# A change to a kernel

A Trainium2 kernel in raw Bass. Each change is traced through the code before it is run; then its result is given, and at the end why.

## The inputs

From the reference program:

~~~python
kernel_name = 'mk_macaron_d2_jaxref_r8_d2c130'
~~~

The reference program's inputs, by name, type and shape:

~~~text
L0_attn_x: float32 [8, 512, 128]
L0_attn_W_in: float32 [400, 128]
L0_attn_conv_w: float32 [384, 4]
L0_attn_conv_b: float32 [384]
L0_attn_A_param: float32 [16]
L0_attn_dt_bias: float32 [16]
L0_attn_W_out: float32 [128, 128]
L0_ffn_w_gate: float32 [8, 128]
L0_ffn_W1: float32 [8, 128, 512]
L0_ffn_b1: float32 [8, 512]
L0_ffn_W2: float32 [8, 512, 128]
L0_ffn_b2: float32 [8, 128]
L1_attn_W_q: float32 [128, 128]
L1_attn_W_k: float32 [128, 128]
L1_attn_W_v: float32 [128, 128]
L1_ffn_wqkv: float32 [2, 128, 1536]
L1_ffn_q_scale: float32 [2, 64]
L1_ffn_k_scale: float32 [2, 64]
L1_ffn_wo: float32 [2, 512, 128]
L1_ffn_ln_g: float32 [2, 128]
L1_ffn_ln_b: float32 [2, 128]
L1_ffn_w1: float32 [2, 128, 682]
L1_ffn_b1: float32 [2, 682]
L1_ffn_w2: float32 [2, 341, 128]
L1_ffn_b2: float32 [2, 128]
~~~

## The kernel

This version passes the check below. Parts that the changes do not touch are left out, as marked.

~~~python
import math
from contextlib import ExitStack
import numpy as np
import concourse.bass as bass
from concourse import mybir
F32 = mybir.dt.float32
F32R = mybir.dt.float32r
BF16 = mybir.dt.bfloat16
ALU = mybir.AluOpType
ACT = mybir.ActivationFunctionType
AX = mybir.AxisListType
P = 128
NB = 8
T = 512
TT = T // P
NE = 8
HC = 4
# ... lines 18 to 26 left out
MC = 3
# ... lines 28 to 30 left out
TOP = 2
HALVES = 2
NH_SEQ = NB // HALVES
CAP = NH_SEQ * T
GROUP = 4
HTILE = 40
NTILE = HALVES * HTILE
RING = 4
AFTER = RING * GROUP
NTAB = NTILE + AFTER
# ... lines 41 to 48 stand in the diff
    (wh, wl), (xh, xl) = w, x
    pe.matmul(out, wh, xh, start=start, stop=False)
    pe.matmul(out, wl, xh, start=False, stop=False)
    return pe.matmul(out, wh, xl, start=False, stop=stop)
START = 1
class Phase(ExitStack):
    def __init__(self, nc):
        super().__init__()
        self.nc, self.sems, self.from_zero = nc, [], []
        self.callback(self.clear)
    def sem(self, name):
        self.sems.append(self.nc.alloc_semaphore(name=name))
        return self.sems[-1]
    def zero_sem(self, name):
        self.from_zero.append(self.nc.alloc_semaphore(name=name))
        return self.from_zero[-1]
    def block(self):
        engines = (self.nc.tensor, self.nc.scalar, self.nc.vector, self.nc.gpsimd)
        for i, s in enumerate(self.sems):
            engines[i % len(engines)].sem_inc(s, START)
# ... lines 69 to 75 stand in the diff
    pass
# ... lines 77 to 86 left out
def load_phase(nc, m, w, x_in, consts, x_sorted):
    with Phase(nc) as c:
# ... lines 89 to 91 left out
        raw_low = c.enter_context(nc.sbuf_tensor("raw_low", [P, P], F32))
        low_in, blanked, spare_out = c.sem("low_in"), c.sem("blanked"), c.sem("spare_out")
        parts = [slice(e, e + PART) for e in range(0, NE, PART)]
        w1_in = [c.sem(f"w1_in{i}") for i in range(len(parts))]
        w2_in = [c.sem(f"w2_in{i}") for i in range(len(parts))]
        rest_in, steps = c.sem("moe_rest_in"), c.sem("moe_split_steps")
        xin = c.enter_context(nc.sbuf_tensor("x_tokens", [P, NB * TT, P], F32))
        consts_in = c.sem("consts_in")
        x_tokens_in = c.sem("x_tokens_in")
        turned = c.sem("x_turned")
        stored = c.sem("x_stored")
        made = c.sem("load_made")
        block = c.enter_context(nc.Block())
        @block.sync
        def _(sp):
# ... lines 107 to 112 stand in the diff
            sp.dma_start(m.steps[:], consts["steps"]).then_inc(rest_in, 16)
# ... lines 114 to 126 stand in the diff
            for i, e in enumerate(parts):
                pool.dma_start(raw1[:, e, :], consts["L0_ffn_W1"][e].rearrange("e d h -> d e h")).then_inc(w1_in[i], 16)
                for k in range(e.start, e.stop):
                    pool.dma_start(raw2[:, k, :, :], consts["L0_ffn_W2"][k].rearrange("(k p) d -> p k d", p=P)).then_inc(w2_in[i], 16)
        @block.vector
# ... lines 132 to 137 stand in the diff
            for i, e in enumerate(parts):
                dve.wait_ge(w1_in[i], 16)
                n = split_weights(dve, [(raw1[:, e], w.w1h[:, e], w.w1l[:, e])], steps, n)
                dve.wait_ge(w2_in[i], 16 * PART)
                n = split_weights(dve, [(raw2[:, e], w.w2[:, e, :, 0], w.w2[:, e, :, 1])], steps, n)
            dve.memset(m.ones_bf[:], 1.0)
            dve.wait_ge(low_in, 16)
            dve.tensor_copy(m.low_bf[:], raw_low[:])
        @block.tensor
        def _(pe):
            pe.wait_ge(consts_in, 32)
            pe.wait_ge(x_tokens_in, 16)
            for b in range(NB):
                if b >= 2:
                    pe.wait_ge(stored, b - 1)
                for t in range(TT):
                    tr = pe.transpose(m.ps[:, b % 2, t * P:(t + 1) * P], xin[:, b * TT + t, :], m.ident[:])
                tr.then_inc(turned, 1)
        @block.scalar
        def _(act):
            for b in range(NB):
                act.wait_ge(turned, b + 1)
                act.activation(m.x[:, b * T:(b + 1) * T], m.ps[:, b % 2, :], ACT.Copy).then_inc(stored, 1)
def store_phase(nc, m, out):
    with Phase(nc) as c:
# ... lines 163 to 166 left out
        block = c.enter_context(nc.Block())
        dst = out.rearrange("b (t p) d -> p (b t) d", p=P)
        @block.tensor
        def _(pe):
            for b in range(NB):
                if b >= 2:
                    pe.wait_ge(ready, b - 1)
                for t in range(TT):
                    col = b * T + t * P
                    tr = pe.transpose(m.ps[:, b % 2, t * P:(t + 1) * P], m.x[:, col:col + P], m.ident[:])
                tr.then_inc(turned, 1)
        @block.scalar
        def _(act):
            for b in range(NB):
                act.wait_ge(turned, b + 1)
                act.activation(xout[:, b * TT:(b + 1) * TT, :].rearrange("p t d -> p (t d)"),
                               m.ps[:, b % 2, :], ACT.Copy).then_inc(ready, 1)
        @block.sync
        def _(sp):
            for b in range(NB):
                sp.wait_ge(ready, b + 1)
                sp.dma_start(dst[:, b * TT:(b + 1) * TT, :], xout[:, b * TT:(b + 1) * TT, :]).then_inc(written, 16)
            sp.wait_ge(written, 16 * NB)
# ... lines 190 to 192 left out
        sb = lambda n: c.enter_context(nc.sbuf_tensor(f"{name}_{n}", [P, T], F32))
        self.xs, self.sq, self.rstd, self.out = sb("xs"), sb("sq"), sb("rstd"), sb("xn")
        sem = lambda n: c.sem(f"{name}_{n}")
# ... lines 196 to 202 left out
    def take(self, eng, n, src, b, after=None):
# ... lines 204 to 235 left out
def held(nc, engine, table, lo, n, top):
# ... lines 237 to 243 stand in the diff
        name = f"moe{app}d"
        sb = lambda n, s, d=F32: c.enter_context(nc.sbuf_tensor(f"{name}_{n}", s, d))
        sem = lambda n: c.sem(f"{name}_{n}")
# ... lines 247 to 249 left out
        gate, rank, pos = sb("gate", [P, TT, NE]), sb("rank", [P, TT, NE]), sb("pos", [P, TT, NE])
# ... lines 251 to 255 left out
        prior, ends = sb("prior", [P, NE, NE]), sb("ends", [P, NE])
# ... lines 257 to 263 stand in the diff
        @block.tensor
        def _(pe):
            def tokens(n):
# ... lines 267 to 272 left out
                if n >= 2:
                    pe.wait_ge(xt_kept, START + n - 1)
                for t in range(TT):
                    tr = pe.transpose(m.ps[:, XB[n % 2], t * P:(t + 1) * P], xn[:, n % 2, t * P:(t + 1) * P], m.ident[:])
                tr.then_inc(xt_turned, 1)
# ... lines 278 to 298 left out
        def _(act):
            act.preload_act_table_set(EXP_LN)
            for b in range(NB + 2):
                if b < NB:
                    lns[b % WAYS].square(act, b // WAYS)
                if 1 <= b <= NB:
                    lns[(b - 1) % WAYS].scale(act, (b - 1) // WAYS)
                if b >= 2:
                    n = b - 2
# ... lines 308 to 315 stand in the diff
            def step(ins_, wait=True):
# ... lines 317 to 354 left out
            def table(h):
                one, size = slice(0, 1), HTILE + (AFTER if h == HALVES - 1 else 0)
                tile_no = m.steps[one, CAP // P:CAP // P + size]
                dve.tensor_copy(tails[:, h, :], base[one]).then_inc(tailed, 1)
# ... lines 359 to 375 left out
                lo = h * HTILE + GROUP
# ... lines 377 to 382 stand in the diff
            for b in range(NB + 3):
# ... lines 384 to 389 left out
                if b >= 3:
                    positions(b - 3)
                    if (b - 3) % NH_SEQ == NH_SEQ - 1:
                        h = (b - 3) // NH_SEQ
                        table(h)
                        if h + 1 < HALVES:
                            step(dve.tensor_copy(base[:], m.base0[:, h + 1, :]))
                if 2 <= b <= NB + 1:
# ... lines 398 to 403 stand in the diff
                for t in range(TT):
# ... lines 405 to 426 stand in the diff
    with Phase(nc) as c:
# ... lines 428 to 441 stand in the diff
        y_out = [sem(f"y_out{i}") for i in range(ROUND)]
        block = c.block()
        @block.tensor
        def _(pe):
            def turn_x(i, k):
# ... lines 447 to 453 stand in the diff
                    pe.wait_ge(split, START + RING * i + q // GROUP + 1)
# ... lines 455 to 460 left out
            def turn_g(i, q):
                pe.wait_ge(gelued, START + ROUND * i + q + 1)
                pe.wait_ge(gl_done, START + ROUND * i + q - 1)
                for k in range(HC):
                    tr = pe.transpose(m.ps[:, GB[q % 2], k * P:(k + 1) * P], g[:, q % 2, k, :], m.ident[:])
                tr.then_inc(g_turned, 1)
            def down(i, q, e):
                pe.wait_ge(gl_done, START + ROUND * i + q + 1)
                pe.wait_ge(y_done, START + ROUND * i + q - 1)
                bank = m.ps[:, YB[q % 2], :]
                flat = w.w2[:].rearrange("p e k s d -> p (e k s d)")
                for k in range(HC):
                    at = lambda n: flat[:, bass.ds(e * (HC * 2 * P) + k * 2 * P, n)]
# ... lines 474 to 476 left out
            def round_of(i, first=False):
                es = held(nc, mybir.EngineType.PE, route.owner, ROUND * i, ROUND + GROUP, NE - 1)
                for q in range(ROUND):
                    up(i, q, es[q + GROUP])
                    if q % GROUP == 1:
                        turn_x(i, q // GROUP + 1)
                    if q >= 2 or not first:
                        turn_g(i, q - 2)
                    if q >= 3 or not first:
                        down(i, q - 3, es[q - 3 + GROUP])
# ... lines 487 to 490 left out
            es = held(nc, mybir.EngineType.PE, route.owner, NTILE, GROUP, NE - 1)
# ... lines 492 to 497 left out
        def _(act):
# ... lines 499 to 505 left out
            def upper(i, q):
                act.wait_ge(g_turned, START + ROUND * i + q + 1)
                act.wait_ge(down_done, START + ROUND * i + q - 1)
                act.activation(gh[:, q % 2, :, :].rearrange("p k d -> p (k d)"), m.ps[:, GB[q % 2], :],
                               ACT.Copy).then_inc(gh_done, 1)
            def round_of(i, first=False):
                for q in range(ROUND):
                    if q % GROUP == 1:
                        keep_x(i, q // GROUP + 1)
                    if q >= 2 or not first:
                        upper(i, q - 2)
                    gelu(i, q)
# ... lines 518 to 523 left out
            upper(NR - 1, ROUND - 1)
        @block.vector
# ... lines 526 to 531 stand in the diff
                dve.wait_ge(up_done, START + ROUND * i + q + 1)
                dve.wait_ge(gelued, START + ROUND * i + q - 1)
                dve.tensor_tensor(pre[:, q % 2, :], m.ps[:, UB[q % 2], :], w.b1[:, bass.ds(e * T, T)], ALU.add).then_inc(biased, 1)
            def lower(i, q):
                dve.wait_ge(gh_done, START + ROUND * i + q + 1)
                dve.tensor_tensor(gl[:, q % 2, :, :].rearrange("p k d -> p (k d)"), m.ps[:, GB[q % 2], :],
                                  gh[:, q % 2, :, :].rearrange("p k d -> p (k d)"), ALU.subtract).then_inc(gl_done, 1)
            def keep_y(i, q, e):
                dve.wait_ge(down_done, START + ROUND * i + q + 1)
                dve.wait_ge(y_out[q % ROUND], START + 16 * (i + q // ROUND))
                dve.tensor_tensor(y[:, q % ROUND, :], m.ps[:, YB[q % 2], :P], w.b2[:, bass.ds(e * P, P)], ALU.add).then_inc(y_copied, 1)
                dve.wait_ge(y_copied, START + ROUND * i + q + 1)
                dve.tensor_tensor(y[:, q % ROUND, :], m.ps[:, YB[q % 2], P:2 * P], y[:, q % ROUND, :], ALU.add).then_inc(y_done, 1)
            def round_of(i, first=False):
                es = held(nc, mybir.EngineType.DVE, route.owner, ROUND * i, ROUND + GROUP, NE - 1)
                for q in range(ROUND):
                    if q >= 4 or not first:
                        keep_y(i, q - 4, es[q])
                    bias(i, q, es[q + GROUP])
                    if q % GROUP == 1:
                        keep_x(i, q // GROUP + 1)
                    if q >= 2 or not first:
                        lower(i, q - 2)
            keep_x(0, 0)
            round_of(0, first=True)
            with dve.Fori(0, NR - 1) as b:
                round_of(b + 1)
            es = held(nc, mybir.EngineType.DVE, route.owner, NTILE, GROUP, NE - 1)
            keep_y(NR - 1, ROUND - 4, es[0])
            lower(NR - 1, ROUND - 2)
            keep_y(NR - 1, ROUND - 3, es[1])
            lower(NR - 1, ROUND - 1)
            keep_y(NR - 1, ROUND - 2, es[2])
# ... lines 565 to 636 stand in the diff
                dve.wait_ge(turned, START + n + 1)
# ... lines 638 to 645 stand in the diff
                    dve.tensor_scalar(acc[:, n % 2, t, :], route.yg[:, n, 0, t, :], route.share[:, n, 0, t:t + 1], None,
# ... lines 647 to 656 left out
        def _(pe):
            for n in range(NB):
                pe.wait_ge(summed, START + TT * (n + 1))
                if n >= 2:
                    pe.wait_ge(x_done, START + n - 1)
                for t in range(TT):
                    tr = pe.transpose(m.ps[:, n % 2, t * P:(t + 1) * P], acc[:, n % 2, t, :], m.ident[:])
                tr.then_inc(turned, 1)
def moe_route(nc, c):
    route = Mem()
# ... lines 667 to 674 stand in the diff
    sb = lambda n, s, d=F32: c.enter_context(nc.sbuf_tensor(n, s, d))
    w.w1h, w.w1l = sb("w1h", [P, NE, T], F32R), sb("w1l", [P, NE, T], F32R)
    w.w2 = sb("w2", [P, NE, HC, 2, P], F32R)
    w.b1, w.gate = sb("b1", [P, NE * T]), sb("w_gate", [P, NE])
    w.b2 = sb("b2", [P, NE * P])
    return w
def ssm_phase(nc, m, ins, route):
    with Phase(nc) as c:
        sb = lambda n, s, d=F32: c.enter_context(nc.sbuf_tensor(f"ssm_{n}", s, d))
        sem = lambda n: c.sem(f"ssm_{n}")
# ... lines 685 to 687 left out
        XB = [4, 5]
# ... lines 689 to 695 left out
        spread_h = sb("spread_h", [P, NB, P])
# ... lines 697 to 709 stand in the diff
        xrep, cg_done, y_done, d1_done = sem("xrep"), sem("cg_done"), sem("y_done"), sem("d1_done")
        rn_ready, yb_done, out_done, x_done, y_kept = sem("rn_ready"), sem("yb_done"), sem("out_done"), sem("x_done"), sem("y_kept")
        rnormed, raw_done, cx_done, cum_done = sem("rnormed"), sem("raw_done"), sem("cx_done"), sem("cum_done")
        block = c.block()
# ... lines 714 to 718 left out
        def _(sp):
            for t, n in LOADS:
                sp.dma_start(t[:], ins[n]).then_inc(ins_in, 16)
            sp.wait_ge(zeroed, START + 1)
            sp.dma_start(w_dt[:, P - NH:P], ins["ssm_w_dt"]).then_inc(ins_in, 16)
            for t, n in LATE_LOADS:
                sp.dma_start(t[:], ins[n]).then_inc(late_in, 16)
        ALL_IN = 16 * (len(LOADS) + 1)
        @block.gpsimd
        def _(pool):
            pool.memset(w_dt[:], 0.0).then_inc(zeroed, 1)
            pool.memset(raw[:, :, 0:3], 0.0).then_inc(zeroed, 1)
# ... lines 731 to 889 left out
        block = c.block()
        @block.tensor
        def _(pe):
            for b in range(NB + 2):
                if b < NB:
                    lns[b % WAYS].centre(pe, b // WAYS, m.x[:, b * T:(b + 1) * T])
                if b >= 2:
                    lns[(b - 2) % WAYS].variance(pe, (b - 2) // WAYS)
        @block.scalar
        def _(act):
            act.preload_act_table_set(EXP_LN)
            for b in range(NB + 2):
                if b < NB:
                    lns[b % WAYS].square(act, b // WAYS)
                if b >= 2:
                    lns[(b - 2) % WAYS].scale(act, (b - 2) // WAYS)
        @block.vector
        def _(dve):
            for b in range(NB):
                lns[b % WAYS].norm(dve, b // WAYS, m.u[:, b * T:(b + 1) * T])
def gated_weights(nc, c, m):
    ws = []
    sb = lambda n, s, d=F32: c.enter_context(nc.sbuf_tensor(n, s, d))
    m.both_bf, m.masks = sb("both_bf", [P, P], BF16), sb("masks_bf", [P, 2, T], BF16)
    m.tiny, m.unscale = sb("tiny", [P, 1]), sb("unscale", [P, 2])
    for l in range(2):
# ... lines 916 to 919 left out
        w.w2 = sb(f"w2_{l}", [P, MC, P])
        w.bias, w.b2 = sb(f"w1_bias{l}", [P, 2 * MC]), sb(f"b2_{l}", [P, 1])
# ... lines 922 to 928 stand in the diff
        sem = lambda n: c.sem(f"last_{n}")
# ... lines 930 to 933 left out
        scales, lnw, b1 = sb("qk_scales", [P, 2, 4, DH]), sb("ln_w", [P, 2, 2]), sb("b1_raw", [P, 2, 2 * MC])
        first_done, summed, turned, x_done = sem("first_done"), sem("summed"), sem("turned"), sem("x_done")
# ... lines 936 to 942 stand in the diff
        def _(sp):
            for l in range(2):
                sp.dma_start(raws[:, l, :], ins["L1_ffn_wqkv"][l]).then_inc(raw_in[l], 16)
                sp.dma_start(raw1s[:, l, :], ins["L1_ffn_w1"][l]).then_inc(raw_in[l], 16)
            for l, w in enumerate(ws):
                sp.dma_start(w.wo[:], ins["L1_ffn_wo"][l].rearrange("(j p) d -> p j d", p=P)).then_inc(rest_in, 16)
                sp.dma_start(w.w2[:MW, 0:2, :], ins["L1_ffn_w2"][l][0:2 * MW, :].rearrange("(j p) d -> p j d", p=MW)).then_inc(rest_in, 16)
# ... lines 950 to 970 stand in the diff
                    dve.tensor_scalar(acc[:, n % 2, t, :], route.yg[:, n, 0, t, :], route.share[:, n, 0, t:t + 1], None,
# ... lines 972 to 981 left out
            def weights(l):
# ... lines 983 to 986 left out
                dve.wait_ge(rest_in, START + REST)
                dve.tensor_tensor(w.tables[:], w.tables[:], scales[:, l, :, :].unsqueeze(1).to_broadcast([P, TT, 4, DH]),
                                  ALU.mult).then_inc(steps, 1)
                dve.wait_ge(biased, START + l + 1)
                dve.tensor_tensor(w.bias[:], m.ps[:, WB, l * 2 * MC:(l + 1) * 2 * MC], b1[:, l, :], ALU.add).then_inc(steps, 1)
                dve.tensor_scalar(raw1, raw1, lnw[:, l, 0:1], None, ALU.mult).then_inc(steps, 1)
# ... lines 993 to 1018 left out
        def _(pe):
# ... lines 1020 to 1029 left out
            for n in range(NB + 2):
                if n < NB:
# ... lines 1032 to 1034 left out
                    for t in range(TT):
                        tr = pe.transpose(m.ps[:, n % 2, t * P:(t + 1) * P], acc[:, n % 2, t, :], m.ident[:])
# ... lines 1037 to 1047 left out
        def _(act):
            act.dma_start(scales[:], ins["qk_scales"]).then_inc(rest_in, 16)
            act.dma_start(lnw[:], ins["ln_w"]).then_inc(rest_in, 16)
            act.dma_start(b1[:], ins["b1_gated"]).then_inc(rest_in, 16)
            for w in ws:
                act.dma_start(w.tables[:], ins["rotary"]).then_inc(rest_in, 16)
            act.dma_start(raw_masks[:], ins["masks"]).then_inc(extras_in, 16)
            act.preload_act_table_set(EXP_LN)
            for n in range(1, NB + 2):
                if n <= NB:
                    lns[(n - 1) % WAYS].square(act, (n - 1) // WAYS)
                if n >= 2:
                    lns[(n - 2) % WAYS].scale(act, (n - 2) // WAYS)
def macaron_phase(nc, m, app, ws, route):
    A, K, S, O, V, F, G = 0, 1, 2, 4, 5, 6, 7
    NT = T // P
# ... lines 1064 to 1070 left out
    with Phase(nc) as c:
        name = f"mac{app}"
        sb = lambda n, s, d=F32: c.enter_context(nc.sbuf_tensor(f"{name}_{n}", s, d))
# ... lines 1074 to 1080 stand in the diff
        qkn = sb("qkn", [P, 2, 2, T])
        qt, kt = sb("qt", [P, HP, P]), sb("kt", [P, HP, WIN + T])
        v, v_even = sb("v", [P, NT, NHD, DH]), sb("v_even", [P, NT, NHD, DH])
        probs, nmax = sb("probs", [P, H2, HP, P]), sb("nmax", [P, H2, HP])
        psum, prec = sb("psum", [P, H2, HP]), sb("prec", [P, H2, HP])
# ... lines 1086 to 1092 stand in the diff
        rotated, squared, added = sem("rotated"), sem("squared"), sem("added")
# ... lines 1094 to 1099 left out
        pv_done, ot_kept, y_done, u_done, v_kept = sem("pv_done"), sem("ot_kept"), sem("y_done"), sem("u_done"), sem("v_kept")
# ... lines 1101 to 1105 left out
        block = c.block()
# ... lines 1107 to 1641 left out
        sb = lambda n, s, d=F32: c.enter_context(nc.sbuf_tensor(f"glob_{n}", s, d))
        sem = lambda n: c.sem(f"glob_{n}")
# ... lines 1644 to 1650 left out
        w_in, steps, hi_done, split, projected = sem("w_in"), sem("steps"), sem("hi_done"), sem("split"), sem("projected")
        squared, v_kept, ss_done, ss_logged, rn_done = sem("squared"), sem("v_kept"), sem("ss_done"), sem("ss_logged"), sem("rn_done")
        k_scaled, q_scaled, feated, x_done = sem("k_scaled"), sem("q_scaled"), sem("feated"), sem("x_done")
        block = c.block()
        Q, K, V, SS = 2, 3, 4, 5
        @block.sync
        def _(sp):
            sp.dma_start(raw[:], ins["qkv_global"]).then_inc(w_in, 16)
        @block.gpsimd
        def _(pool):
            ln.take(pool, 0, m.x, 0)
            ln.take(pool, 1, m.x, 1)
            with pool.Fori(0, NB) as b:
                ln.take(pool, b + 2, m.x, b + 2)
# ... lines 1665 to 1743 left out
def constants():
    k = {"ident": IDENT, "center": IDENT - np.float32(1.0 / P)}
    e = np.arange(NE)
# ... lines 1747 to 1752 stand in the diff
    sp = np.zeros((P, NS, P), np.float32)
    sh = np.zeros((P, NB, P), np.float32)
# ... lines 1755 to 1779 left out
    for sc, by in ((scale, f32(8.0)), (1.0 / scale, f32(1.0))):
# ... lines 1781 to 1784 left out
def build(nc, ins, out):
    with ExitStack() as c:
        m = Mem()
        sb = lambda n, s, d=F32: c.enter_context(nc.sbuf_tensor(n, s, d))
        m.x = sb("x", [P, (NB + 2) * T])
        m.ident, m.center, m.mean_of = sb("ident", [P, P]), sb("center", [P, P]), sb("mean_of", [P, P])
        m.eps, m.before = sb("eps", [P, 1]), sb("before", [P, NE, NE])
# ... lines 1792 to 1816 stand in the diff
            macaron_phase(nc, m, 1, ws, route)
        store_phase(nc, m, out)
def arrays(inp):
# ... lines 1820 to 1841 left out
    for i in range(2 * MC):
        n = min(MW, HID - (i % MC) * MW)
        lo = (i // MC) * HID + (i % MC) * MW
        b1[:n, :, i] = a["L1_ffn_b1"][:, lo:lo + n].T
# ... lines 1846 to 1852 stand in the diff
def kernel(**inputs):
# ... lines 1854 to 1859 left out
    ins = {n: nc.dram_tensor(f"in_{n}", a[n].shape, mybir.dt.from_np(a[n].dtype), kind="ExternalInput").ap() for n in USED}
# ... lines 1861 to 1864 left out
~~~

## The check

Each version is built for the chip and then run in the instruction-level simulator with its race detector on. The run must end, and the outputs must be finite and agree with the reference within bounds. A version can fail by a data race, a semaphore race, a deadlock, NaN or inf, wrong values, a read of memory that it has not written, or a refusal by the build. The simulator fills memory that was never written with NaN and refuses most reads of bytes that still belong to an earlier tile. The race detector takes semaphore waits and drains, with what follows from them, as order. Queue order serves between TensorE's matmuls and transposes, except in the row-tile case below; on another engine it does not order a compute instruction's write after an earlier compute instruction's read, whatever the distance. It also counts as data races, when nothing orders them, two engines on one PSUM bank and 32-partition quadrant, reads included; two matmuls from different row tiles of one tiling mode into one bank and quadrant; and two Pool instructions in which different Q7 cores both read or both write the same 16 partitions, the cores being counted from each operand's start partition. A wait on an engine's compute instruction covers its earlier compute instructions. Most reads of SBUF or PSUM bytes last written under another tensor's name are refused, padding included.

## Change 1, to the kernel above

~~~diff
--- before.py
+++ after.py
@@ -41,8 +41,8 @@
 REGION = CAP + P
 HSTRIDE = (NE + 1) * REGION
 ROWS = HALVES * HSTRIDE
-FILL = 3
-WIDE = 6
+WIDE = P + 16
+PAIRS = TOP * NB * T
 BURST = 4
 SS_SCALE = 65536.0
 def mm3(pe, out, w, x, start=True, stop=True):
@@ -69,7 +69,7 @@
         self.nc.all_engine_barrier()
         return self.enter_context(self.nc.Block())
     def clear(self):
-        if self.sems:
+        if self.sems or self.from_zero:
             self.nc.clear_and_free_semaphores(self.sems + self.from_zero)
             self.nc.all_engine_barrier()
 class Mem:
@@ -107,6 +107,7 @@
             sp.dma_start(m.ident[:], consts["ident"]).then_inc(consts_in, 16)
             sp.dma_start(xin[:], x_in.rearrange("b (t p) d -> p (b t) d", p=P)).then_inc(x_tokens_in, 16)
             sp.dma_start(m.center[:], consts["center"]).then_inc(consts_in, 16)
+            sp.dma_start(m.ids[:], consts["ids"]).then_inc(rest_in, 16)
             sp.dma_start(w.gate[:], consts["gate_t"]).then_inc(rest_in, 16)
             sp.dma_start(m.before[:], consts["before"]).then_inc(rest_in, 16)
             sp.dma_start(m.base0[:], consts["base0"]).then_inc(rest_in, 16)
@@ -114,13 +115,13 @@
             sp.dma_start(raw_low[:], consts["low"]).then_inc(low_in, 16)
             sp.dma_start(w.b2[:], consts["b2_flat"].to_broadcast([P, NE * P])).then_inc(rest_in, 16)
             sp.dma_start(w.b1[:], consts["b1_flat"].to_broadcast([P, NE * T])).then_inc(rest_in, 16)
-            sp.wait_ge(blanked, 2)
+            sp.wait_ge(blanked, 3)
             for h in range(HALVES):
                 lo = h * HSTRIDE + NE * REGION
                 sp.dma_start(x_sorted[lo:lo + REGION, :].rearrange("(s p) d -> p s d", p=P),
-                             m.blank[:].unsqueeze(1).to_broadcast([P, REGION // P, P])).then_inc(spare_out, 16)
+                             m.blank[:].unsqueeze(1).to_broadcast([P, REGION // P, WIDE])).then_inc(spare_out, 16)
             sp.wait_ge(consts_in, 32)
-            sp.wait_ge(rest_in, 96)
+            sp.wait_ge(rest_in, 112)
             sp.wait_ge(spare_out, 16 * HALVES)
         @block.gpsimd
         def _(pool):
@@ -132,6 +133,9 @@
         def _(dve):
             dve.memset(m.blank[:], 0.0).then_inc(blanked, 1)
             dve.memset(m.x[:, NB * T:], 0.0).then_inc(blanked, 1)
+            dve.wait_ge(rest_in, 16)
+            dve.wait_ge(blanked, 1)
+            dve.tensor_copy(m.blank[:, P:P + 1], m.ids[:, PAIRS // P:]).then_inc(blanked, 1)
             dve.memset(m.mean_of[:], 1.0 / P)
             dve.memset(m.eps[:], LN_EPS)
             n = 0
@@ -237,7 +241,7 @@
     return nc.values_load_multi_w_load_instructions(
         table[0:1, bass.ds(lo, n)], engines=(engine,), min_val=0, max_val=top,
         skip_runtime_bounds_check_because="the table is made of counts that the shapes bound")[1]
-def dispatch_phase(nc, m, app, w, route, x_sorted, y_sorted):
+def dispatch_phase(nc, m, app, w, route, x_sorted):
     WAYS = 2
     LB, XB, PB = 4, [5, 6], 7
     with Phase(nc) as c:
@@ -257,7 +261,7 @@
         past, spent = sb("past", [P, HTILE + AFTER, NE]), sb("spent", [P, HTILE + AFTER, NE])
         owner, skipped, row = sb("owner", [P, HTILE + AFTER]), sb("skipped", [P, HTILE + AFTER]), sb("row", [P, HTILE + AFTER])
         logits_done, peeled, exped, xt_turned, xt_kept = (sem(n) for n in ("logits", "peeled", "exped", "xt_turned", "xt_kept"))
-        tails, tailed, blank_out = sb("tails", [1, HALVES, NE], mybir.dt.int32), sem("tailed"), sem("blank_out")
+        tails, tailed, marked = sb("tails", [1, HALVES, NE], mybir.dt.int32), sem("tailed"), sem("marked")
         selected, ranked, placed, indexed, chain = (sem(n) for n in ("selected", "ranked", "placed", "indexed", "chain"))
         scattered = c.zero_sem(f"{name}_scattered")
         block = c.block()
@@ -308,8 +312,10 @@
                     act.wait_ge(peeled, START + n + 1)
                     act.activation(gate[:], gate[:], ACT.Exp).then_inc(exped, 1)
                     act.wait_ge(xt_turned, START + n + 1)
-                    act.activation(route.xt[:, n, :, :].rearrange("q t d -> q (t d)"), m.ps[:, XB[n % 2], :],
-                                   ACT.Copy).then_inc(xt_kept, 1)
+                    for k in range(TOP):
+                        kept = act.activation(route.xt[:, k, n, :, :P], m.ps[:, XB[n % 2], :].rearrange("q (t d) -> q t d", d=P),
+                                              ACT.Copy)
+                    kept.then_inc(xt_kept, 1)
         @block.vector
         def _(dve):
             count = [0]
@@ -377,6 +383,9 @@
                 step(dve.tensor_copy(route.rows[:, lo:lo + size], row[one, :size]), False)
                 step(dve.tensor_scalar(owner[one, :size], owner[one, :size], float(NE - 1), None, ALU.min))
                 step(dve.tensor_copy(route.owner[:, lo:lo + size], owner[one, :size]))
+            dve.memset(route.xt[:, :, :, :, P:], 0.0).then_inc(marked, 1)
+            dve.wait_ge(marked, START + 1)
+            dve.tensor_copy(route.xt[:, :, :, :, P:P + 1], m.ids[:, :PAIRS // P].rearrange("q (k n t o) -> q k n t o", k=TOP, n=NB, o=1)).then_inc(marked, 1)
             step(dve.memset(route.owner[:, :GROUP], 0), False)
             step(dve.memset(route.rows[:, :GROUP], 0), False)
             step(dve.tensor_copy(base[:], m.base0[:, 0, :]))
@@ -398,6 +407,7 @@
                     select(b - 2)
         @block.gpsimd
         def _(pool):
+            pool.wait_ge(marked, START + 2)
             for n in range(NH_SEQ):
                 pool.wait_ge(xt_kept, START + n + 1)
                 pool.wait_ge(indexed, START + n + 1)
@@ -405,22 +415,17 @@
                     for k in range(TOP):
                         pool.indirect_dma_start(
                             x_sorted[:, :], bass.IndirectOffsetOnAxis(ap=route.index[:, n, k, t:t + 1], axis=0),
-                            route.xt[:, n, t, :], None).then_inc(scattered, 16)
+                            route.xt[:, k, n, t, :], None).then_inc(scattered, 16)
                     if t % BURST == BURST - 1:
                         pool.wait_ge(scattered, 16 * TOP * (TT * n + t + 1))
-        if app == 0:
-            @block.sync
-            def _(sp):
-                wide = y_sorted.rearrange("(p f c r) d -> f p c (r d)", p=P, f=FILL, r=WIDE)
-                for f in range(FILL):
-                    sp.dma_start(wide[f], m.x[:, NB * T:NB * T + WIDE * P].unsqueeze(1).to_broadcast([P, ROWS // P // FILL // WIDE, WIDE * P])).then_inc(m.y_blank, 16)
-                for h in range(HALVES):
-                    sp.wait_ge(tailed, START + h + 1)
-                    at = held(nc, mybir.EngineType.SP, tails[:, h, :], 0, NE, ROWS - P)
-                    for e in range(NE):
-                        sp.dma_start(x_sorted[bass.ds(at[e], P), :], m.blank[:]).then_inc(blank_out, 16)
-                sp.wait_ge(blank_out, START + 16 * NE * HALVES)
-def experts_phase(nc, m, app, w, route, x_sorted, y_sorted):
+        @block.sync
+        def _(sp):
+            for h in range(HALVES):
+                sp.wait_ge(tailed, START + h + 1)
+                at = held(nc, mybir.EngineType.SP, tails[:, h, :], 0, NE, ROWS - P)
+                for e in range(NE):
+                    sp.dma_start(x_sorted[bass.ds(at[e], P), :], m.blank[:]).then_inc(m.tail_out, 16)
+def experts_phase(nc, m, app, w, route, x_sorted, y_tokens):
     XB, UB, GB, YB = 0, [1, 2], [3, 4], [5, 6]
     ROUND = RING * GROUP
     NR = NTILE // ROUND
@@ -428,14 +433,15 @@
         name = f"moe{app}e"
         sb = lambda n, s, d=F32: c.enter_context(nc.sbuf_tensor(f"{name}_{n}", s, d))
         sem = lambda n: c.sem(f"{name}_{n}")
-        xs = sb("xs", [P, RING, GROUP, P])
+        xs = sb("xs", [P, RING, GROUP, WIDE])
+        goal = sb("goal", [P, NTILE + GROUP], mybir.dt.uint32)
         xh, xl = sb("xh", [P, 2, GROUP, P], F32R), sb("xl", [P, 2, GROUP, P], F32R)
         pre, g = sb("pre", [P, 2, T]), sb("g", [P, 2, HC, P])
         gh, gl = sb("gh", [P, 2, HC, P], F32R), sb("gl", [P, 2, HC, P], F32R)
         y = sb("y", [P, ROUND, P])
         x_turned, xh_done, split, up_done, biased = (sem(n) for n in ("x_turned", "xh_done", "split", "up_done", "biased"))
         y_copied = sem("y_copied")
-        scattered, gathered = c.zero_sem(f"{name}_scattered"), c.zero_sem(f"{name}_gathered")
+        scattered, aimed = c.zero_sem(f"{name}_scattered"), sem("aimed")
         gelued, g_turned, gh_done, gl_done, down_done, y_done = (
             sem(n) for n in ("gelued", "g_turned", "gh_done", "gl_done", "down_done", "y_done"))
         x_in = [sem(f"x_in{i}") for i in range(RING)]
@@ -447,7 +453,7 @@
                 pe.wait_ge(x_in[k % RING], START + 16 * GROUP * (i + k // RING + 1))
                 pe.wait_ge(split, START + RING * i + k)
                 for t in range(GROUP):
-                    tr = pe.transpose(m.ps[:, XB, t * P:(t + 1) * P], xs[:, k % RING, t, :], m.ident[:])
+                    tr = pe.transpose(m.ps[:, XB, t * P:(t + 1) * P], xs[:, k % RING, t, :P], m.ident[:])
                 tr.then_inc(x_turned, 1)
             def up(i, q, e):
                 if q % GROUP == 0:
@@ -526,6 +532,7 @@
         def _(dve):
             def keep_x(i, k):
                 dve.wait_ge(xh_done, START + RING * i + k + 1)
+                dve.tensor_copy(goal[:, bass.ds(ROUND * i + GROUP * k, GROUP)], xs[:, k % RING, :, P]).then_inc(aimed, 1)
                 dve.tensor_tensor(xl[:, k % 2, :, :].rearrange("p t d -> p (t d)"), m.ps[:, XB, :],
                                   xh[:, k % 2, :, :].rearrange("p t d -> p (t d)"), ALU.subtract).then_inc(split, 1)
             def bias(i, q, e):
@@ -565,72 +572,60 @@
             keep_y(NR - 1, ROUND - 1, es[3])
         @block.gpsimd
         def _(pool):
-            for n in range(NH_SEQ, NB):
-                for t in range(TT):
-                    for k in range(TOP):
-                        pool.indirect_dma_start(
-                            x_sorted[:, :], bass.IndirectOffsetOnAxis(ap=route.index[:, n, k, t:t + 1], axis=0),
-                            route.xt[:, n, t, :], None).then_inc(scattered, 16)
-                    if t % BURST == BURST - 1:
-                        pool.wait_ge(scattered, 16 * TOP * (TT * (n - NH_SEQ) + t + 1))
-            for i in range(ROUND):
-                pool.wait_ge(y_out[i], START + 16 * len(range(i, HTILE, ROUND)))
-            for n in range(NH_SEQ):
-                for t in range(TT):
-                    for k in range(TOP):
-                        pool.indirect_dma_start(
-                            route.yg[:, n, k, t, :], None, y_sorted[:, :],
-                            bass.IndirectOffsetOnAxis(ap=route.index[:, n, k, t:t + 1], axis=0)).then_inc(gathered, 16)
-                    if t % BURST == BURST - 1:
-                        pool.wait_ge(gathered, 16 * TOP * (TT * n + t + 1))
+            def send_x(j):
+                n, t, k = NH_SEQ + j // (TT * TOP), j // TOP % TT, j % TOP
+                pool.indirect_dma_start(
+                    x_sorted[:, :], bass.IndirectOffsetOnAxis(ap=route.index[:, n, k, t:t + 1], axis=0),
+                    route.xt[:, k, n, t, :], None).then_inc(scattered, 16)
+            def send_y(q):
+                pool.wait_ge(aimed, START + q // GROUP + 1)
+                pool.wait_ge(y_done, START + q + 1)
+                pool.indirect_dma_start(
+                    y_tokens[:, :], bass.IndirectOffsetOnAxis(ap=goal[:, q:q + 1], axis=0),
+                    y[:, q % ROUND, :], None).then_inc(y_out[q % ROUND], 16)
+            ROWS_LEFT = TOP * TT * (NB - NH_SEQ)
+            for j in range(BURST * TOP):
+                send_x(j)
+            pool.wait_ge(scattered, 16 * BURST * TOP)
+            for q in range(NTILE):
+                send_y(q)
+                if BURST * TOP + q < ROWS_LEFT:
+                    send_x(BURST * TOP + q)
         @block.sync
         def _(sp):
             def load(n, at):
                 if n == HTILE // GROUP:
                     sp.wait_ge(scattered, 16 * TOP * TT * (NB - NH_SEQ))
+                    sp.wait_ge(m.tail_out, 16 * NE * HALVES * (app + 1))
                 if n >= RING:
                     sp.wait_ge(x_turned, START + n - RING + 1)
+                    sp.wait_ge(aimed, START + n - RING + 1)
                 for t in range(GROUP):
                     sp.dma_start(xs[:, n % RING, t, :], x_sorted[bass.ds(at[t], P), :]).then_inc(x_in[n % RING], 16)
-            def store(n, at):
-                sp.wait_ge(y_done, START + n + 1)
-                sp.dma_start(y_sorted[bass.ds(at, P), :], y[:, n % ROUND, :]).then_inc(y_out[n % ROUND], 16)
             def rows_of(n):
                 return held(nc, mybir.EngineType.SP, route.rows, GROUP * (n + 1), GROUP, ROWS - P)
-            for n in range(RING):
+            def results(h):
+                for i in range(ROUND):
+                    sp.wait_ge(y_out[i], START + 16 * len(range(i, HTILE * (h + 1), ROUND)))
+                for n in range(h * NH_SEQ, (h + 1) * NH_SEQ):
+                    sp.dma_start(route.yg[:, n, :, :, :].rearrange("q k t d -> q (k t) d"),
+                                 y_tokens[n * TOP * T:(n + 1) * TOP * T, :].rearrange("(s p) d -> p s d", p=P)).then_inc(m.y_in[n], 16)
+            LAST = NTILE // GROUP
+            sp.wait_ge(m.tail_out, 16 * NE * (HALVES * app + 1))
+            for n in range(LAST + RING):
                 load(n, rows_of(n))
-            if app == 0:
-                sp.wait_ge(m.y_blank, 16 * FILL)
-            for n in range(NTILE // GROUP):
-                at = rows_of(n - 1) if n else None
-                load(n + RING, rows_of(n + RING))
-                if n:
-                    for t in range(GROUP):
-                        store((n - 1) * GROUP + t, at[t])
-            at = rows_of(NTILE // GROUP - 1)
-            for t in range(GROUP):
-                store(NTILE - GROUP + t, at[t])
-            for i in range(ROUND):
-                sp.wait_ge(y_out[i], START + 16 * (NTILE // ROUND))
+            results(0)
+            results(1)
             for k in range(RING):
                 sp.wait_ge(x_in[k], START + 16 * GROUP * (NTILE // ROUND + 1))
-def combine_phase(nc, m, app, route, y_sorted):
+def combine_phase(nc, m, app, route):
     with Phase(nc) as c:
         name = f"moe{app}c"
         sb = lambda n, s: c.enter_context(nc.sbuf_tensor(f"{name}_{n}", s, F32))
         sem = lambda n: c.sem(f"{name}_{n}")
         acc = sb("acc", [P, 2, TT, P])
         first_done, summed, turned, x_done = sem("first_done"), sem("summed"), sem("turned"), sem("x_done")
-        y_in = [c.zero_sem(f"{name}_y_in{n}") for n in range(NH_SEQ, NB)]
         block = c.block()
-        @block.gpsimd
-        def _(pool):
-            for n in range(NH_SEQ, NB):
-                for t in range(TT):
-                    for k in range(TOP):
-                        pool.indirect_dma_start(
-                            route.yg[:, n, k, t, :], None, y_sorted[:, :],
-                            bass.IndirectOffsetOnAxis(ap=route.index[:, n, k, t:t + 1], axis=0)).then_inc(y_in[n - NH_SEQ], 16)
         @block.vector
         def _(dve):
             def add(n):
@@ -638,8 +633,7 @@
                 xb = m.x[:, n * T:(n + 1) * T]
                 dve.tensor_tensor(xb, m.ps[:, n % 2, :], xb, ALU.add).then_inc(x_done, 1)
             for n in range(NB):
-                if n >= NH_SEQ:
-                    dve.wait_ge(y_in[n - NH_SEQ], 16 * TOP * TT)
+                dve.wait_ge(m.y_in[n], 16 * (app + 1))
                 if n >= 2:
                     dve.wait_ge(turned, START + n - 1)
                 for t in range(TT):
@@ -667,8 +661,9 @@
     sb = lambda n, s, d=F32: c.enter_context(nc.sbuf_tensor(f"route_{n}", s, d))
     route.index, route.share = sb("index", [P, NB, TOP, TT], mybir.dt.uint32), sb("share", [P, NB, TOP, TT])
     route.owner, route.rows = sb("owner", [1, NTAB + GROUP], mybir.dt.int32), sb("rows", [1, NTAB + GROUP], mybir.dt.int32)
-    route.yg = sb("yg", [P, NB, TOP, TT, P])
-    route.xt = route.yg[:, NH_SEQ:, :, :, :].rearrange("q n k t d -> q (n k t d)").rearrange("q (n t d) -> q n t d", n=NB, t=TT)
+    route.pool = sb("pool", [P, PAIRS // P * WIDE])
+    route.yg = route.pool[:, :PAIRS].rearrange("q (n k t d) -> q n k t d", n=NB, k=TOP, d=P)
+    route.xt = route.pool[:].rearrange("q (k n t d) -> q k n t d", k=TOP, n=NB, d=WIDE)
     return route
 def moe_weights(nc, c):
     w = Mem()
@@ -697,13 +692,13 @@
         chunk_mask = sb("chunk_mask", [P, T])
         raw = sb("raw", [P, 3, T + 3])
         cbx = sb("cbx", [P, 3, T])
-        spare = route.yg[:].rearrange("q n k t d -> q (n k t d)")
-        z, az, ez, lz, cum, grow, fall, carry = (
-            spare[:, i * 2 * T:(i + 1) * 2 * T].rearrange("q (k t) -> q k t", k=2) for i in range(8))
+        spare = route.pool
+        z, az, ez, lz, cum, grow, fall, carry, yb = (
+            spare[:, i * 2 * T:(i + 1) * 2 * T].rearrange("q (k t) -> q k t", k=2) for i in range(9))
         state, rnorm = sb("state", [P, T]), sb("rnorm", [P, T])
         be, ce = sb("be", [P, T]), sb("ce", [P, T])
         d1, g, cg = sb("d1", [P, 2, T]), sb("g", [P, 2, T]), sb("cg", [P, 2, T])
-        y, yb = sb("y", [P, T]), sb("yb", [P, 2, T])
+        y = sb("y", [P, T])
         late_in = sem("late_in")
         ins_in, zeroed, stepped, conved = sem("ins_in"), sem("zeroed"), sem("stepped"), sem("conv_in")
         chain, absd, exped, logged, curves = sem("chain"), sem("absd"), sem("exped"), sem("logged"), sem("curves")
@@ -922,7 +917,7 @@
         w.tables = sb(f"tables{l}", [P, TT, 4, DH])
         ws.append(w)
     return ws
-def last_combine_phase(nc, m, route, y_sorted, ws, ins):
+def last_combine_phase(nc, m, app, route, ws, ins):
     WAYS, WB = 2, 7
     with Phase(nc) as c:
         sb = lambda n, s, d=F32: c.enter_context(nc.sbuf_tensor(f"last_{n}", s, d))
@@ -936,7 +931,6 @@
         raw_in = [sem(f"raw_in{l}") for l in range(2)]
         rest_in, rest2_in, extras_in = sem("rest_in"), sem("rest2_in"), sem("extras_in")
         biased, steps, cleared = sem("biased"), sem("steps"), sem("cleared")
-        y_in = [c.zero_sem(f"last_y_in{n}") for n in range(NH_SEQ, NB)]
         block = c.block()
         REST = 16 * (3 + 2 * 4)
         @block.sync
@@ -950,21 +944,11 @@
                 sp.dma_start(w.w2[:HID - 2 * MW, 2, :], ins["L1_ffn_w2"][l][2 * MW:HID, :]).then_inc(rest_in, 16)
                 sp.dma_start(w.b2[:], ins["b2_gated"][l]).then_inc(rest2_in, 16)
             sp.wait_ge(rest2_in, START + 32)
-        @block.gpsimd
-        def _(pool):
-            for n in range(NH_SEQ, NB):
-                for t in range(TT):
-                    for k in range(TOP):
-                        pool.indirect_dma_start(
-                            route.yg[:, n, k, t, :], None, y_sorted[:, :],
-                            bass.IndirectOffsetOnAxis(ap=route.index[:, n, k, t:t + 1], axis=0)).then_inc(y_in[n - NH_SEQ], 16)
-                pool.wait_ge(y_in[n - NH_SEQ], 16 * TOP * TT)
         @block.vector
         def _(dve):
             done = [START]
             def combine(n):
-                if n >= NH_SEQ:
-                    dve.wait_ge(y_in[n - NH_SEQ], 16 * TOP * TT)
+                dve.wait_ge(m.y_in[n], 16 * (app + 1))
                 if n >= 2:
                     dve.wait_ge(turned, START + n - 1)
                 for t in range(TT):
@@ -1074,7 +1058,7 @@
         sem = lambda n: c.sem(f"{name}_{n}")
         hs = sb("hs", [P, T])
         hh, hl = sb("hh", [P, T], F32R), sb("hl", [P, T], F32R)
-        spare = route.yg[:].rearrange("q n k t d -> q (n k t d)")
+        spare = route.pool
         turned = spare[:, :4 * T].rearrange("q (i k t) -> q i k t", i=2, k=2)
         sums, squares = (spare[:, i * T:(i + 2) * T].rearrange("q (k t) -> q k t", k=2) for i in (4, 6))
         ss, rn, rc = sb("ss", [P, 2, NHD]), sb("rn", [P, 2, NHD]), sb("rc", [P, 2, NHD])
@@ -1086,7 +1070,8 @@
         pts, ot = sb("pts", [P, H2, T]), sb("ot", [P, HP, P])
         fs, fq, fr, fn = sb("fs", [P, T]), sb("fq", [P, T]), sb("fr", [P, T]), sb("fn", [P, T])
         fh, fl = sb("fh", [P, T], F32R), sb("fl", [P, T], F32R)
-        gate, prod = sb("gate", [P, MC, T]), sb("prod", [P, MC, T])
+        gate = sb("gate", [P, MC, T])
+        prod = spare[:, 8 * T:(8 + MC) * T].rearrange("q (i t) -> q i t", i=MC)
         zeroed, blanked = sem("zeroed"), sem("blanked")
         taken, hi_done, split = sem("taken"), sem("hi_done"), sem("split")
         qk_projected, v_projected = sem("qk_projected"), sem("v_projected")
@@ -1747,6 +1732,8 @@
     base0 = np.arange(HALVES)[:, None] * HSTRIDE + e[None, :] * REGION
     k["base0"] = np.tile(base0.astype(np.float32), (P, 1, 1))
     k["steps"] = np.tile(np.concatenate([np.arange(CAP // P) * P, np.arange(HTILE + AFTER)]).astype(np.float32), (P, 1))
+    blocks = np.arange(PAIRS // P).reshape(NB, TOP, TT).transpose(1, 0, 2).reshape(-1)
+    k["ids"] = (np.append(blocks, PAIRS // P)[None, :] * P + np.arange(P)[:, None]).astype(np.float32)
     k["low"] = np.triu(np.ones((P, P), np.float32), 1)
     k["before"] = np.tile((e[None, :] < e[:, None]).astype(np.float32), (P, 1, 1))
     r = np.arange(P)
@@ -1792,25 +1779,25 @@
         m.ps = c.enter_context(nc.psum_tensor("banks", [P, 8, T], F32))
         m.base0, m.steps = sb("base0", [P, HALVES, NE]), sb("steps", [P, CAP // P + HTILE + AFTER])
         m.low_bf, m.ones_bf = sb("low_bf", [P, P], BF16), sb("ones_bf", [P, P], BF16)
-        m.blank = sb("blank", [P, P])
-        x_sorted = nc.dram_tensor("x_sorted", [ROWS, P], F32)
-        y_sorted = nc.dram_tensor("y_sorted", [ROWS, P], F32)
+        m.blank, m.ids = sb("blank", [P, WIDE]), sb("ids", [P, PAIRS // P + 1])
+        x_sorted = nc.dram_tensor("x_sorted", [ROWS, WIDE], F32)
+        y_tokens = nc.dram_tensor("y_tokens", [PAIRS + P, P], F32)
         route = moe_route(nc, c)
+        far = c.enter_context(Phase(nc))
+        m.tail_out, m.y_in = far.zero_sem("tail_out"), [far.zero_sem(f"y_in{n}") for n in range(NB)]
         with ExitStack() as moe:
             w = moe_weights(nc, moe)
-            with Phase(nc) as fill:
-                m.y_blank = fill.sem("y_blank")
-                load_phase(nc, m, w, ins["L0_attn_x"], ins, x_sorted.ap())
-                dispatch_phase(nc, m, 0, w, route, x_sorted.ap(), y_sorted.ap())
-                experts_phase(nc, m, 0, w, route, x_sorted.ap(), y_sorted.ap())
-                combine_phase(nc, m, 0, route, y_sorted.ap())
+            load_phase(nc, m, w, ins["L0_attn_x"], ins, x_sorted.ap())
+            dispatch_phase(nc, m, 0, w, route, x_sorted.ap())
+            experts_phase(nc, m, 0, w, route, x_sorted.ap(), y_tokens.ap())
+            combine_phase(nc, m, 0, route)
             ssm_phase(nc, m, ins, route)
-            dispatch_phase(nc, m, 1, w, route, x_sorted.ap(), y_sorted.ap())
-            experts_phase(nc, m, 1, w, route, x_sorted.ap(), y_sorted.ap())
+            dispatch_phase(nc, m, 1, w, route, x_sorted.ap())
+            experts_phase(nc, m, 1, w, route, x_sorted.ap(), y_tokens.ap())
         with ExitStack() as gated:
             m.u = gated.enter_context(nc.sbuf_tensor("u", [P, (NB + 2) * T], F32))
             ws = gated_weights(nc, gated, m)
-            last_combine_phase(nc, m, route, y_sorted.ap(), ws, ins)
+            last_combine_phase(nc, m, 1, route, ws, ins)
             macaron_phase(nc, m, 0, ws, route)
             global_phase(nc, m, ins)
             entry_phase(nc, m, 1)
@@ -1846,7 +1833,7 @@
     a["b1_gated"] = b1
     a["qkv_global"] = t(np.stack([a[f"L1_attn_W_{n}"].T for n in "qkv"], 1))
     return a
-USED = ["L0_attn_x", "L0_ffn_W1", "L0_ffn_W2", "gate_t", "b1_flat", "b2_flat", "before", "base0", "steps", "low", "ident", "center",
+USED = ["L0_attn_x", "L0_ffn_W1", "L0_ffn_W2", "gate_t", "b1_flat", "b2_flat", "before", "base0", "steps", "ids", "low", "ident", "center",
         "ssm_w_in", "ssm_w_dt", "ssm_w_dtx", "ssm_w_out", "ssm_conv_w", "ssm_conv_b", "ssm_a", "ssm_dt_b",
         "spread_p", "gather_p", "spread_h", "chunk_mask", "masks", "rotary", "b2_gated", "qk_scales", "ln_w", "b1_gated", "qkv_global",
         "L1_ffn_wqkv", "L1_ffn_wo", "L1_ffn_w1", "L1_ffn_w2"]
~~~

### Trace

1. Hunks in order.
   - Constants: `FILL` goes, `WIDE = 144`, `PAIRS = 8192`.
   - `Phase.clear` also runs when only `from_zero` semaphores exist.
   - Load phase: `m.ids` is loaded on `rest_in`, which now totals 112. DVE makes a third `blanked` increment, and the spare rows become 144 wide.
   - Dispatch: `y_sorted` goes. `marked` is added. ACT writes `route.xt` twice per n. DVE fills columns P onward. Pool waits for `marked`. SP blanks tails in both apps on `m.tail_out`.
   - Experts: `xs` is wider. `goal` and `aimed` are new. `send_x`/`send_y` run on Pool, and `results` on SP.
   - Combine and last combine: the Pool gathers go, and the waits move to `m.y_in[n]`.
   - Route: `route.pool` holds `yg` and `xt` as overlapping views.
   - SSM and macaron: `yb` and `prod` move into `spare`.
   - Constants and build: `ids`, `y_tokens`, and the `far` phase.

2. Shapes. `ids` has `PAIRS // P + 1 = 65` columns. Column 64 holds 8192 + p. `m.ids[:, PAIRS // P:]` is [P, 1], matching `m.blank[:, P:P + 1]`. `blocks` in order (k, n, t) holds n*8 + k*4 + t, which matches `xt` viewed as (k n t d). Pair id = that value*128 + p. `results` reads `y_tokens[n*1024:(n+1)*1024]` as (s p) with s = k*4 + t, so the values go back to the right slots. `pool` has 64*144 = 9216 floats. Nine SSM slices of 1024 end at exactly 9216, and `prod` ends at 11*512 = 5632. The views fit.

3. Load phase, `blanked`. The memsets give 1 and 2, and the copy gives 3. `dve.wait_ge(blanked, 1)` can only be met by the first DVE memset or by something after it on DVE, so the write of column P follows the memset of `blank`. SP waits for 3 before sending. This closes.

4. Load phase, `rest_in`. Question: does `dve.wait_ge(rest_in, 16)` prove that `m.ids` has landed? SP issues `dma_start(m.ids[:], ...).then_inc(rest_in, 16)` and then, with no wait between them, the loads of `w.gate`, `m.before`, `m.base0`, `m.steps`, `w.b2` and `w.b1`. All increment the same semaphore; the final wait for 7*16 = 112 agrees with seven DMAs. The Trainium skill's DMA page says that completion is not FIFO per issuing engine, and that two in-flight DMAs sharing one semaphore can fill the count with engine increments of the later one. With the later DMAs in flight, 16 can be made of, for example, ten increments from `ids` and six from `gate`. Nothing on SP holds `gate` back until DVE has passed its wait. So different increments can meet the wait, and `dve.tensor_copy(m.blank[:, P:P + 1], m.ids[:, 64:])` may read unlanded ids. The neighbouring `low_in` is its own semaphore, and the other waits here (`consts_in` 32, `w1_in[i]` 16, `w2_in[i]` 16*PART) are full totals. Nothing printed closes this one.

5. Dispatch marking. The DVE memset of columns P.. gives `marked` START+1, and the copy gives START+2. The copy waits for the first, and Pool waits for START+2 before any scatter. `m.ids` is complete by then, because the load phase waited for 112 and a barrier follows. ACT writes columns :P only, which are disjoint. `kept` is the second activation and its increment covers the first.

6. `tail_out`. In app 0, SP issues eight tail DMAs for h = 0 and, after `tailed` START+2, eight for h = 1, without waiting for the first eight. The old full wait on `blank_out` is gone. Experts waits with `sp.wait_ge(m.tail_out, 16 * NE * (HALVES * app + 1))` = 128, out of a possible 256. If the h = 1 DMAs are also in flight, their increments can make up part of the 128. This is the same kind of fault: x rows loaded for half 0 may not have their blank tails. In app 1 the wait is 384 of 512, likewise. The later waits for 256 and 512 are full totals.

7. `goal` and `xs`. PE waits for the full `x_in` count before transposing; then `x_turned`, `xh_done` and DVE `keep_x` follow, so the read of column P is ordered. `load(n)` waits for `x_turned` and `aimed` at START+n-3, the count for tile group n-4, so the overwrite follows both reads. The last `keep_x(4, 4)` writes `goal[:, 80:84]` of 84 columns. `send_y(q)` waits for group q//4: q = 0 needs START+1, and q = 79 needs START+20. Both are reached.

8. `y` slots. `keep_y` for q = 16 waits for `y_out[0]` START+16, given by `send_y(0)`, so each slot has one DMA in flight. `results(0)` waits for 3 completions in slots 0..7 and 2 in slots 8..15; `results(1)` waits for 5 each. `send_x` sends 8 first and then 24 more, and `ROWS_LEFT = 32` agrees. `load(10)` waits for all 32. Pool's early `send_y` calls need only half-0 tiles, so no cycle appears. Overwriting `xt` bytes through `yg` comes after SP's wait for all the scatters.

9. Padding rows. `send_y` from different tiles can name the same `y_tokens` rows 8192 + j. `send_y(q)` does not wait for `send_y(q - 1)` to land, so writes to these dummy rows may overlap in time. Their content is never read, but it is a possible DRAM write-write race. It comes well after the load phase. How the tables place empty tiles is left out, though partly filled tiles already collide through the tail ids.

10. `far` semaphores start at zero, and `y_in[n]` gets one DMA per app; waits of 16 and 32 are clean. The combine of app 0 finished its wait long before the second.

11. Weighing. Step 4 is met first, in the load phase, and depends only on printed lines: a partial-count wait on a semaphore shared by seven unordered DMAs. Step 6 repeats the pattern in experts, and step 9 comes later still. The forecast is a semaphore race at `dve.wait_ge(rest_in, 16)`.

Verdict before the run: it fails with a semaphore race (chance of passing: 7 in 100).

### Result

The version failed with a semaphore race.

~~~text
SemaphoreRace: DVE (I-88) waits for semaphore $120 moe_rest_in >= 16, which can be met by SP (I-55) (incremented it to 16) and also by SP (I-62) (incremented it to 112): on hardware the wait may pass after either.
~~~

## Trying a fix

Step 4 found this: DVE I-88 waits for $120 moe_rest_in >= 16, while SP I-55 reaches 16 and SP I-62 reaches 112. The ids load needs its own semaphore. Step 6's partial wait on `m.tail_out` is the same slip, mended with one semaphore per half.

~~~diff
--- before.py
+++ after.py
@@ -96,4 +96,5 @@
         w2_in = [c.sem(f"w2_in{i}") for i in range(len(parts))]
         rest_in, steps = c.sem("moe_rest_in"), c.sem("moe_split_steps")
+        ids_in = c.sem("ids_in")
         xin = c.enter_context(nc.sbuf_tensor("x_tokens", [P, NB * TT, P], F32))
         consts_in = c.sem("consts_in")
@@ -108,5 +109,5 @@
             sp.dma_start(xin[:], x_in.rearrange("b (t p) d -> p (b t) d", p=P)).then_inc(x_tokens_in, 16)
             sp.dma_start(m.center[:], consts["center"]).then_inc(consts_in, 16)
-            sp.dma_start(m.ids[:], consts["ids"]).then_inc(rest_in, 16)
+            sp.dma_start(m.ids[:], consts["ids"]).then_inc(ids_in, 16)
             sp.dma_start(w.gate[:], consts["gate_t"]).then_inc(rest_in, 16)
             sp.dma_start(m.before[:], consts["before"]).then_inc(rest_in, 16)
@@ -122,5 +123,5 @@
                              m.blank[:].unsqueeze(1).to_broadcast([P, REGION // P, WIDE])).then_inc(spare_out, 16)
             sp.wait_ge(consts_in, 32)
-            sp.wait_ge(rest_in, 112)
+            sp.wait_ge(rest_in, 96)
             sp.wait_ge(spare_out, 16 * HALVES)
         @block.gpsimd
@@ -134,5 +135,5 @@
             dve.memset(m.blank[:], 0.0).then_inc(blanked, 1)
             dve.memset(m.x[:, NB * T:], 0.0).then_inc(blanked, 1)
-            dve.wait_ge(rest_in, 16)
+            dve.wait_ge(ids_in, 16)
             dve.wait_ge(blanked, 1)
             dve.tensor_copy(m.blank[:, P:P + 1], m.ids[:, PAIRS // P:]).then_inc(blanked, 1)
@@ -425,5 +426,5 @@
                 at = held(nc, mybir.EngineType.SP, tails[:, h, :], 0, NE, ROWS - P)
                 for e in range(NE):
-                    sp.dma_start(x_sorted[bass.ds(at[e], P), :], m.blank[:]).then_inc(m.tail_out, 16)
+                    sp.dma_start(x_sorted[bass.ds(at[e], P), :], m.blank[:]).then_inc(m.tail_out[h], 16)
 def experts_phase(nc, m, app, w, route, x_sorted, y_tokens):
     XB, UB, GB, YB = 0, [1, 2], [3, 4], [5, 6]
@@ -597,5 +598,5 @@
                 if n == HTILE // GROUP:
                     sp.wait_ge(scattered, 16 * TOP * TT * (NB - NH_SEQ))
-                    sp.wait_ge(m.tail_out, 16 * NE * HALVES * (app + 1))
+                    sp.wait_ge(m.tail_out[1], 16 * NE * (app + 1))
                 if n >= RING:
                     sp.wait_ge(x_turned, START + n - RING + 1)
@@ -612,5 +613,5 @@
                                  y_tokens[n * TOP * T:(n + 1) * TOP * T, :].rearrange("(s p) d -> p s d", p=P)).then_inc(m.y_in[n], 16)
             LAST = NTILE // GROUP
-            sp.wait_ge(m.tail_out, 16 * NE * (HALVES * app + 1))
+            sp.wait_ge(m.tail_out[0], 16 * NE * (app + 1))
             for n in range(LAST + RING):
                 load(n, rows_of(n))
@@ -1785,5 +1786,6 @@
         route = moe_route(nc, c)
         far = c.enter_context(Phase(nc))
-        m.tail_out, m.y_in = far.zero_sem("tail_out"), [far.zero_sem(f"y_in{n}") for n in range(NB)]
+        m.tail_out = [far.zero_sem(f"tail_out{h}") for h in range(HALVES)]
+        m.y_in = [far.zero_sem(f"y_in{n}") for n in range(NB)]
         with ExitStack() as moe:
             w = moe_weights(nc, moe)
~~~

Only the ids load raises `ids_in`, so 16 means that it landed; six loads leave `rest_in` at 96. Each half's eight tail stores raise their own semaphore to 128 in app 0 and 256 in app 1, and app 0's full counts are met before app 1 begins. Two more semaphores are allocated. The main risk is step 9: scatters of different tiles may write the same padding rows of `y_tokens` unordered, which the first fault may have hidden. Chance of passing: 66 in 100.

The patched version stopped with an error in the simulator.

~~~text
RuntimeError: Attempt to update semaphore #128 moe0e_y_out0 in software dma but it must start at 0 and instead its value is 1
~~~

### A second try, on top of the first

The first fault is gone, and one that it hid shows. The message says that a software DMA tries to update #128 `moe0e_y_out0`, which holds 1 instead of starting at 0. `y_out` comes from `sem`, and `c.block()` raises every such semaphore by `START`. Before the change SP stored `y`; change 1 made Pool's `send_y` increment `y_out`, so its semaphores now belong in `from_zero`, as `scattered` does. A repair has to allocate them with `c.zero_sem` and take `START` out of both kinds of wait, in `keep_y` and `results`; no other START-based semaphore is incremented by a printed Pool DMA. Step 9 remains: padding rows of different tiles name the same `y_tokens` rows, with nothing between two `send_y` DMAs. Each now waits for the one before it.

~~~diff
--- before.py
+++ after.py
@@ -447,5 +447,5 @@
             sem(n) for n in ("gelued", "g_turned", "gh_done", "gl_done", "down_done", "y_done"))
         x_in = [sem(f"x_in{i}") for i in range(RING)]
-        y_out = [sem(f"y_out{i}") for i in range(ROUND)]
+        y_out = [c.zero_sem(f"{name}_y_out{i}") for i in range(ROUND)]
         block = c.block()
         @block.tensor
@@ -547,5 +547,5 @@
             def keep_y(i, q, e):
                 dve.wait_ge(down_done, START + ROUND * i + q + 1)
-                dve.wait_ge(y_out[q % ROUND], START + 16 * (i + q // ROUND))
+                dve.wait_ge(y_out[q % ROUND], 16 * (i + q // ROUND))
                 dve.tensor_tensor(y[:, q % ROUND, :], m.ps[:, YB[q % 2], :P], w.b2[:, bass.ds(e * P, P)], ALU.add).then_inc(y_copied, 1)
                 dve.wait_ge(y_copied, START + ROUND * i + q + 1)
@@ -580,4 +580,6 @@
                     route.xt[:, k, n, t, :], None).then_inc(scattered, 16)
             def send_y(q):
+                if q:
+                    pool.wait_ge(y_out[(q - 1) % ROUND], 16 * ((q - 1) // ROUND + 1))
                 pool.wait_ge(aimed, START + q // GROUP + 1)
                 pool.wait_ge(y_done, START + q + 1)
@@ -608,5 +610,5 @@
             def results(h):
                 for i in range(ROUND):
-                    sp.wait_ge(y_out[i], START + 16 * len(range(i, HTILE * (h + 1), ROUND)))
+                    sp.wait_ge(y_out[i], 16 * len(range(i, HTILE * (h + 1), ROUND)))
                 for n in range(h * NH_SEQ, (h + 1) * NH_SEQ):
                     sp.dma_start(route.yg[:, n, :, :, :].rearrange("q k t d -> q (k t) d"),
~~~

The sixteen semaphores start at 0 and climb by 16, five times each, to 80. Waits in `keep_y` begin at 0, which is met at once, also for b = 0 in the loop; both waits in `results` count whole DMAs. `send_y(q)` needs only the landing of tile q - 1, so no cycle arises, and padding writes are ordered. Risks are a loop wait whose value is 0 and a later fault, in values or space, not yet reached. Chance of passing: 72 in 100.

The patched version passed the check.

The patched version passes, though it was not run on a chip. The `ids_in` and `c.zero_sem` hunks cure the two reported faults. The `tail_out` split and the wait on tile q - 1 were not tested alone, and the latter orders more than needed: it bars overlap between the scatters of full tiles too. "Needs only the landing" is false: `send_y` also waits for `aimed` and `y_done`. "Nothing between two" overlooks `keep_y`, which orders tiles sixteen apart.

## Why change 1 failed

The deciding rule stands in the first message and in the Trainium skill's DMA page: a count that DMAs in flight share can be filled by the later one. The kernel before the change was protected because the only printed wait on `rest_in` was SP's full total of 96. A chip could be harmed too (not run): DVE could copy ids that had not arrived, and the spare rows and the blank tails, both stored from `m.blank`, could carry wrong targets.

The second rule stands in the other message: a semaphore that a software DMA increments must start at 0. SP's stores of `y` were no software DMAs, so `START` did no harm there before the change.

The trace in hindsight. The forecast was right, and step 4 decided it. Step 6's second fault is real by the same rule, though no run reported it; the patched version lacks it, with a semaphore per half and waits of `16 * NE * (app + 1)`. Step 8 counted the `y_out` waits but did not ask whether a semaphore that starts at `START` may serve a Pool DMA, which the first patched run refused. Step 9's doubt is not settled: neither message names `y_tokens`, and the patched version orders those scatters, so its pass does not show whether they would have been reported.

To carry over. When a change adds a partial-count wait on a semaphore that several unordered DMAs increment, check whether a later DMA can supply the count; a load consumed early is safe with its own semaphore, a wait for the full total, or every increment beyond the counted ones ordered after the wait or after the increments that it counts. When a DMA moves to Pool, check also that its semaphore starts at 0.
